# A change to a kernel

A Trainium2 kernel in raw Bass. Each change is traced through the code before it is run; then its result is given, and at the end why.

## The inputs

The reference program's inputs, by name, type and shape:

~~~text
L0_attn_x: float32 [8, 256, 256]
L0_attn_Wq: float32 [256, 2048]
L0_attn_Wk: float32 [256, 512]
L0_attn_Wv: float32 [256, 512]
L0_attn_Wo: float32 [2048, 256]
L0_ffn_Wr: float32 [8, 256]
L0_ffn_Wg: float32 [8, 176, 256]
L0_ffn_Wu: float32 [8, 176, 256]
L0_ffn_Wd: float32 [8, 256, 176]
L0_ffn_Wsg: float32 [352, 256]
L0_ffn_Wsu: float32 [352, 256]
L0_ffn_Wsd: float32 [256, 352]
L0_c: float32 [8, 256]
L0_wmod: float32 [256, 1536]
L1_attn_wq_codes: float32 [256, 2048]
L1_attn_wq_scales: float32 [8, 2048]
L1_attn_bq: float32 [2048]
L1_attn_wk_codes: float32 [256, 2048]
L1_attn_wk_scales: float32 [8, 2048]
L1_attn_bk: float32 [2048]
L1_attn_wv_codes: float32 [256, 2048]
L1_attn_wv_scales: float32 [8, 2048]
L1_attn_bv: float32 [2048]
L1_attn_wo_codes: float32 [2048, 256]
L1_attn_wo_scales: float32 [64, 256]
L1_attn_bo: float32 [256]
L1_ffn_router_w: float32 [8, 256]
L1_ffn_down_w: float32 [8, 16, 256]
L1_ffn_up_w: float32 [8, 256, 16]
L1_c: float32 [8, 256]
L1_wmod: float32 [256, 1536]
~~~

## The kernel

This version passes the check below. Parts that the changes do not touch are left out, as marked.

~~~python
from contextlib import ExitStack
import concourse.bass as bass
from concourse import mybir
from concourse.alu_op_type import AluOpType as ALU
F32 = mybir.dt.float32
F32R = mybir.dt.float32r
U32 = mybir.dt.uint32
ACT = mybir.ActivationFunctionType
AX = mybir.AxisListType
P = 128
B, S, D = 8, 256, 256
TOK = 2 * S
NP = B // 2
NT = TOK // P
NC = D // P
# ... lines 16 to 28 left out
SA, CA, GA, SB, CB, GB = range(6)
PASSES = ((1, 0), (0, 1), (0, 0))
PIECE = 512
# ... lines 32 to 50 left out
class NormSems:
    def __init__(self, sem, name, residual=True, norm=True):
        self.residual = residual
        if residual:
            self.scaled = sem(name + "_branch_scaled")
            self.back = sem(name + "_branch_turned")
            self.x_new = sem(name + "_x_new")
        if not norm:
            return
        self.mod = sem(name + "_mod_copied")
# ... lines 61 to 64 left out
        self.xhat = sem(name + "_xhat")
# ... lines 66 to 70 left out
def scale_branch(act, s, p, y_of, gate, bias, ys, batches=2):
    for c in range(NC):
        for b in range(batches):
            kw = {} if bias is None else {"bias": bias[:, c, b:b + 1]}
            act.activation(ys[:, c, b * S:(b + 1) * S], y_of(c, b), ACT.Identity,
                           scale=gate[:, c, b:b + 1], **kw).then_inc(s.scaled, 1)
# ... lines 77 to 82 left out
def turn_branch(pe, s, p, ys, ident, banks):
    pe.wait_ge(s.scaled, p * 4 + 4)
    for half in range(2):
        turn_half(pe, s, half, ys, ident, banks[half])
def add_half(dve, s, p, half, x, bank):
    dve.wait_ge(s.back, p * 2 + (half + 1))
    xs = x[:, 2 * half:2 * half + 2, :].rearrange("p t d -> p (t d)")
    dve.tensor_tensor(xs, xs, bank[:, :], ALU.add).then_inc(s.x_new, 1)
def add_branch(dve, s, p, x, banks):
    for half in range(2):
        add_half(dve, s, p, half, x, banks[half])
def norm_stats(dve, s, p, x, tmp):
    if s.residual:
        hold(dve, s.x_new, p * 2 + 2, s.passed)
    for t in range(NT):
        dve.bn_stats(tmp.stats[:, t, :], x[:, t, :]).then_inc(s.stats, 1)
    hold(dve, s.stats, p * 4 + 4, s.passed)
    for t in range(NT):
        dve.bn_aggr(tmp.mv[:, t, :], tmp.stats[:, t, :]).then_inc(s.aggr, 1)
    dve.wait_ge(s.aggr, p * 4 + 4)
    dve.tensor_scalar(tmp.var[:, :], tmp.mv[:, :, 1], EPS, None, ALU.add).then_inc(s.var, 1)
# ... lines 104 to 106 left out
def norm_scale(dve, s, p, x, tmp):
    dve.wait_ge(s.rstd, p + 1)
    for t in range(NT):
        dve.tensor_scalar(tmp.xhat[:, t, :], x[:, t, :], tmp.mv[:, t, 0:1], tmp.rstd[:, t:t + 1],
                          ALU.subtract, ALU.mult).then_inc(s.xhat, 1)
def norm_dve(dve, s, p, x, tmp):
    norm_stats(dve, s, p, x, tmp)
    norm_scale(dve, s, p, x, tmp)
def turn_chunk(pe, s, c, tmp, ident, bank):
    for t in range(NT):
        mm = pe.transpose(bank[:, t * P:(t + 1) * P], tmp.xhat[:, t, c * P:(c + 1) * P], ident[:, :])
    mm.then_inc(s.turned, 1)
def turn_norm(pe, s, p, tmp, ident, banks):
    pe.wait_ge(s.xhat, p * 4 + 4)
    for c in range(NC):
        turn_chunk(pe, s, c, tmp, ident, banks[c])
def modulate_chunk(act, s, p, c, shift, scale1, tmp, bank):
    act.wait_ge(s.turned, p * 2 + (c + 1))
    for b in range(2):
        act.activation(tmp.h[:, c, b * S:(b + 1) * S], bank[:, b * S:(b + 1) * S],
                       ACT.Identity, bias=shift[:, c, b:b + 1],
                       scale=scale1[:, c, b:b + 1]).then_inc(s.h, 1)
def modulate(act, s, p, shift, scale1, tmp, banks):
    for c in range(NC):
        modulate_chunk(act, s, p, c, shift, scale1, tmp, banks[c])
def split_chunk(dve, s, p, c, tmp, hT):
    hold(dve, s.h, p * 4 + (2 * c + 2), s.passed)
    dve.tensor_copy(hT[:, 0, c, :], tmp.h[:, c, :]).then_inc(s.hi, 1)
# ... lines 135 to 137 left out
def split_h(dve, s, p, tmp, hT):
    for c in range(NC):
        split_chunk(dve, s, p, c, tmp, hT)
def copy_mod(dve, s, p, mod, cur):
    dve.tensor_copy(cur[:, :, :], mod[:, :, bass.ds(p * 2, 2)]).then_inc(s.mod, 1)
# ... lines 143 to 148 left out
        self.xhat = sb("xhat", [P, NT, D])
        self.h = sb("h_full", [P, NC, TOK])
def kinds(cur, kind):
    return cur[:, kind * NC:(kind + 1) * NC, :]
# ... lines 153 to 235 left out
def ge(eng, sem, value):
    if not isinstance(value, int) or value > 0:
        eng.wait_ge(sem, value)
def hold(eng, sem, value, passed):
    eng.wait_ge(sem, value)
    eng.sem_inc(passed)
def turns(pair):
    return (pair + 1) % 2 if isinstance(pair, int) else pair - 1
def other(pair):
    return pair % 2 if isinstance(pair, int) else pair * -1 + 2
def has(pair, by):
    return not isinstance(pair, int) or 0 <= pair + by < NP
def over_pairs(eng, group, body):
    body(group, 0)
    with eng.Fori(1, NP - 1) as p:
        body(group, p)
    body(group, NP - 1)
# ... lines 253 to 259 left out
class Attention:
    def __init__(self, nc, ctx, held, layer, nq, nk, vcols, score_cols):
        def sb(n, shape, dt=F32):
            return ctx.enter_context(nc.sbuf_tensor(f"a{layer}_{n}", shape, dt))
        def sem(n):
            held.append(nc.alloc_semaphore(f"a{layer}_{n}"))
            return held[-1]
# ... lines 267 to 286 left out
        self.sb, self.sem = sb, sem
# ... lines 288 to 411 left out
def attention0(nc, held, wbuf, h_dram, w_dram, yacc, bank, const):
# ... lines 413 to 417 left out
    b_q, b_k, b_s, b_t, b_o, b_y = bank[0], bank[1], bank[2:4], bank[4], bank[5], bank[6:8]
# ... lines 419 to 424 left out
    with ExitStack() as ctx:
        a = Attention(nc, ctx, held, 0, HG, 2, HD, cols)
        hT = a.sb("hT", [P, 2, NC, TOK], F32R)
# ... lines 428 to 434 left out
        def _(sp):
# ... lines 436 to 448 left out
        def _(pe):
# ... lines 450 to 483 left out
            def body(group, pair):
# ... lines 485 to 524 left out
        def _(act):
# ... lines 526 to 541 left out
            def body(group, pair):
# ... lines 543 to 579 left out
        def _(dve):
# ... lines 581 to 587 left out
            def turn_hi(turn, dst, reader):
                ge(dve, a.s_mm, reader)
# ... lines 590 to 598 left out
            def k_hi(group, pair, buf):
                step = step_of(group, pair)
                turn_hi(k_turn(step), a.kT[:, buf, 0, :], (step - 1) * HG * 2)
            def body(group, pair):
                step = step_of(group, pair)
                nxt, prev = after(group, pair), before(group, pair)
                for h in range(HG):
# ... lines 606 to 615 left out
                    if h == 2 and nxt is not None:
                        k_hi(*nxt, other(pair))
# ... lines 618 to 638 left out
                    if h == 1 and prev is not None:
                        a.take_sums(dve, step_of(*prev), *prev, yacc, b_y)
                    a.probs_lo(dve, n, 1, b_t, cols)
            k_direct(0, 0)
            k_hi(0, 0, turns(0))
# ... lines 644 to 650 left out
            for group in range(NG):
                over_pairs(dve, group, body)
            a.out_lo(dve, slot_of(last_slot), HG - 1, b_o, None)
            a.take_sums(dve, NG * NP - 1, NG - 1, NP - 1, yacc, b_y)
        @block.gpsimd
        def _(pool):
            def rotate(turn, sin, dst):
                pool.wait_ge(rot_half, turn * 2 + 2)
                for i in range(2):
                    half = turned[:, i * S:(i + 1) * S]
# ... lines 661 to 664 left out
                ge(pool, rot_lo, turn)
# ... lines 666 to 672 left out
            def k(group, pair, buf):
                rotate(k_turn(step_of(group, pair)), const.sin_k, a.kT[:, buf, :, :])
            def body(group, pair):
                nxt = after(group, pair)
                q((group, pair, 3))
                if nxt is not None:
                    k(*nxt, other(pair))
                    for h in range(3):
                        q((*nxt, h))
            k(0, 0, turns(0))
            for h in range(3):
                q((0, 0, h))
            for group in range(NG):
                over_pairs(pool, group, body)
def attention1(nc, held, wbuf, hT2, hv, h_dram, w_dram, yacc, bank, const):
# ... lines 688 to 692 left out
    b_qk, b_s, b_t, b_o, b_y = bank[0:2], bank[2:4], bank[4], bank[5], bank[6:8]
# ... lines 694 to 698 left out
    with ExitStack() as ctx:
        a = Attention(nc, ctx, held, 1, 2, 2, HG * HD, cols)
        buf = (a.qT, a.kT)
# ... lines 702 to 706 left out
        def _(sp):
# ... lines 708 to 711 left out
            for it in range(NG * NP):
                if it:
                    sp.wait_ge(a.h_loaded, it * 16)
                ge(sp, a.k_mm, (it - 1) * HG)
                sp.dma_start(hT2[:, turns(it % NP), :, :, :].bitcast(F32).rearrange("p a c t -> p (a c t)"),
                             h_dram[it % NP]).then_inc(a.h_loaded, 16)
                ge(sp, a.v_mm, it * NT)
# ... lines 719 to 721 left out
                if it % NP == 1 and group < NG:
                    ge(sp, a.o_mm, (group - 1) * NP * HG)
                    weights(group)
        @block.tensor
        def _(pe):
            def qk(where, i, turn):
# ... lines 728 to 734 left out
                else:
                    ge(pe, lo_done[i], slot_of(where))
                w_of = (wts.q, wts.k)[i]
                split_matmuls(pe, b_qk[i][:, :],
                              [(lambda hl, c=c: w_of(wbuf[group % 2], hl, c, h),
                                lambda hl, c=c: hT2[:, turn, hl, c, :]) for c in range(NC)]
# ... lines 741 to 765 left out
            def out(where):
                group, pair, h = where
                a.project_out(pe, slot_of(where), h, step_of(group, pair), wts, wbuf[group % 2], b_y)
            def body(group, pair):
                for h in range(HG):
                    n = slot_of((group, pair, h))
                    fetch, head = ahead(group, pair, h, 2), ahead(group, pair, h, 1)
                    last, last2 = back(group, pair, h, 1), back(group, pair, h, 2)
                    turn = turns(pair) if h < 2 else other(pair)
                    if head is not None:
                        scores(head, 0)
                    if fetch is not None:
                        qk(fetch, Q, turn)
                    if last is not None:
                        pv(last)
                    a.turn_probs(pe, n, h, 0, t_parts, b_t, const.ident)
                    if fetch is not None:
                        qk(fetch, K, turn)
                    if head is not None:
                        scores(head, 1)
                    if h == 0:
                        v(group, pair, 0)
                        v(group, pair, 1)
                    if last2 is not None:
                        out(last2)
                    if h == 0:
                        v(group, pair, 2)
                        v(group, pair, 3)
                    a.turn_probs(pe, n, h, 1, t_parts, b_t, const.ident)
            for h in range(2):
                qk((0, 0, h), Q, turns(0))
                qk((0, 0, h), K, turns(0))
            for b in range(2):
                scores(first, b)
            for group in range(NG):
                over_pairs(pe, group, body)
# ... lines 802 to 805 left out
        def _(act):
            def qk(where, i):
                n = slot_of(where)
                act.wait_ge(mm_done[i], n + 1)
                ge(act, a.s_mm, n * 2 - 2)
                act.activation(buf[i][:, where[2] % 2, 0, :], b_qk[i][:, :], ACT.Identity,
                               bias=bias(i, where)).then_inc(hi_done[i], 1)
            def v(step, t):
                act.wait_ge(a.v_mm, step * NT + (t + 1))
                ge(act, a.pv_mm, step * HG * 2)
# ... lines 816 to 818 left out
            def body(group, pair):
                step = step_of(group, pair)
                for h in range(HG):
                    n = slot_of((group, pair, h))
                    fetch, head, last = ahead(group, pair, h, 2), ahead(group, pair, h, 1), back(group, pair, h, 1)
                    if head is not None:
                        exponentials(head, 0)
                    if fetch is not None:
                        qk(fetch, Q)
                    if last is not None:
                        a.out_hi(act, slot_of(last), last[2], b_o, bias(2, last))
                    a.probs_hi(act, n, 0, b_t, cols)
                    if fetch is not None:
                        qk(fetch, K)
                    if head is not None:
                        exponentials(head, 1)
                    if h == 0:
                        for t in range(NT):
                            v(step, t)
                    a.probs_hi(act, n, 1, b_t, cols)
# ... lines 839 to 843 left out
            for group in range(NG):
                over_pairs(act, group, body)
            a.out_hi(act, slot_of(final), HG - 1, b_o, bias(2, final))
        @block.vector
        def _(dve):
            def qk(where, i):
                dve.wait_ge(hi_done[i], slot_of(where) + 1)
                dst = buf[i][:, where[2] % 2, :, :]
# ... lines 852 to 858 left out
            def body(group, pair):
                step = step_of(group, pair)
                for h in range(HG):
                    n = slot_of((group, pair, h))
                    fetch, head, last = ahead(group, pair, h, 2), ahead(group, pair, h, 1), back(group, pair, h, 1)
                    if head is not None:
                        a.maxima(dve, slot_of(head), 0, s_parts, b_s)
                    for b in range(2):
                        a.inverses(dve, n, h, b)
                        a.normalize_dve(dve, n, h, b, s_parts)
                    if fetch is not None:
                        qk(fetch, Q)
                    if last is not None:
                        a.out_lo(dve, slot_of(last), last[2], b_o, bias(2, last))
                    a.probs_lo(dve, n, 0, b_t, cols)
                    if head is not None:
                        a.maxima(dve, slot_of(head), 1, s_parts, b_s)
                    if fetch is not None:
                        qk(fetch, K)
                    if h == 0:
                        for t in range(NT):
                            v(step, t)
                    if h == 1 and before(group, pair) is not None:
                        prev = before(group, pair)
                        a.take_sums(dve, step_of(*prev), *prev, yacc, b_y)
                    a.probs_lo(dve, n, 1, b_t, cols)
# ... lines 885 to 889 left out
            for group in range(NG):
                over_pairs(dve, group, body)
            a.out_lo(dve, slot_of(final), HG - 1, b_o, bias(2, final))
            a.take_sums(dve, NG * NP - 1, NG - 1, NP - 1, yacc, b_y)
STAGES = 3
def piece0(ins, group, i):
# ... lines 896 to 898 left out
    if i == 2:
        return [(at, D, w.rearrange("(c p) n -> p c n", p=P)[:, :, group * HD:(group + 1) * HD])
                for at, w in ((0, wk), (D, wv))]
    h = group * HG + (i - 3) * 2
    return [(0, PIECE, wo[h * HD:(h + 2) * HD, :].rearrange("(h p) n -> p h n", p=P))]
def start(nc, held, ins, persistent, x_all, h_dram, w_dram, bank):
    rb_gu, rb_d, dd, wr, mod, gbo, const = (persistent[k] for k in
                                            ("gu", "down", "small", "routers", "mod", "gbo", "const"))
    with ExitStack() as ctx:
        def sb(n, shape, dt=F32):
            return ctx.enter_context(nc.sbuf_tensor("s_" + n, shape, dt))
        def sem(n):
            held.append(nc.alloc_semaphore("s_" + n))
            return held[-1]
        c_rows = sb("c_rows", [B, 2, D])
        c_silu = sb("c_silu", [B, 2, D])
        c_T = sb("c_T", [P, 2 * NC * B])
        wmod = sb("wmod", [P, NC, 6 * D])
        rows = sb("rows", [3 * HEADS + NC, P])
        r_rows = sb("r_rows", [E, 2, D])
        raw_g = sb("raw_g", [P, NR, D])
        raw_u = sb("raw_u", [P, NR, D])
        raw_d = sb("raw_d", [P, NC, NR * P])
        raw_s = sb("raw_s", [P, 2, NSH, D])
        raw_sd = sb("raw_sd", [P, NC, FS])
        raw_small = sb("raw_small", [P, D])
# ... lines 925 to 930 left out
        hT = sb("hT", [P, 2, NC, TOK], F32R)
        cur = sb("cur", [P, 6 * NC, 2])
        tmp = NormTiles(lambda n, s: sb(n, s))
# ... lines 934 to 948 left out
        SOURCES = [2 if i == 2 else 1 for _, i in PIECES]
        block = ctx.enter_context(nc.Block())
        @block.sync
        def _(sp):
# ... lines 953 to 958 left out
            for i, k in enumerate(("bq", "bk", "bv", "bo")):
# ... lines 960 to 1009 left out
        def _(pe):
# ... lines 1011 to 1066 left out
            with pe.Fori(0, NP) as p:
                turn_norm(pe, n_, p, tmp, const.ident, bank[5:7])
        def weight_parts(n):
# ... lines 1070 to 1074 left out
            if n < 2 * NJ:
                j, w = n - NJ, width(n - NJ)
                return src[0:w, 0:D], [rb_d[0:w, hl, j, :] for hl in range(2)]
            return src[:, :], [dd[:, hl, :] for hl in range(2)]
        @block.scalar
        def _(act):
# ... lines 1081 to 1087 left out
            for n in range(NJ + NJ + 1):
                act.wait_ge(s_wT, n + 1)
                src, (hi, _) = weight_parts(n)
# ... lines 1091 to 1096 left out
            with act.Fori(0, NP) as p:
                modulate(act, n_, p, kinds(cur, SA), kinds(cur, CA), tmp, bank[5:7])
                act.wait_ge(n_.lo, p * 2 + 2)
                act.dma_start(h_dram[p], hT[:, :, :, :].bitcast(F32).rearrange("p a c t -> p (a c t)")
# ... lines 1101 to 1103 left out
        def _(dve):
# ... lines 1105 to 1118 left out
            dve.tensor_copy(mod[:, :, :, :].rearrange("p l k b -> p (l k b)"),
# ... lines 1120 to 1122 left out
            for c_kind, g_kind in ((CA, GA), (CB, GB)):
                scale = mod[:, :, c_kind * NC:(c_kind + 1) * NC, :]
                gate = mod[:, :, g_kind * NC:(g_kind + 1) * NC, :]
# ... lines 1126 to 1139 left out
            for c in range(NC):
                ga1 = mod[:, 1, GA * NC + c, :]
                ins_ = dve.tensor_scalar(gbo[:, c, :], ga1, const.biasT[:, 3 * HEADS + c:3 * HEADS + c + 1],
# ... lines 1143 to 1149 left out
            with dve.Fori(0, NP) as p:
                copy_mod(dve, n_, p, mod[:, 0], cur)
                x = x_all[:, bass.ds(p * NT, NT), :]
                norm_dve(dve, n_, p, x, tmp)
                ge(dve, s_hout, p * 16)
                split_h(dve, n_, p, tmp, hT)
        @block.gpsimd
        def _(pool):
# ... lines 1158 to 1162 left out
            with pool.Fori(0, NP) as p:
                norm_pool(pool, n_, p, tmp, const.minus_half)
def piece1(ins, group, i):
    if i < 6:
        w, c = "qkv"[i // 2], i % 2
        codes, scales = ins[f"L1_attn_w{w}_codes"], ins[f"L1_attn_w{w}_scales"]
        cols = bass.ds(group * PIECE, PIECE)
# ... lines 1170 to 1172 left out
    return ([(k * D, D, codes[bass.ds((first + k) * HD, HD), :]) for k in range(2)],
            [(k * D, D, scales[bass.ds((first + k) * 4, 4), :]) for k in range(2)])
def feed_forward0(nc, held, ins, persistent, spare, yacc, h_dram, w_dram, x_dram, bank):
    gu, down, wr, mod, const = (persistent[k] for k in ("gu", "down", "routers", "mod", "const"))
    PIECES = 8
    with ExitStack() as ctx:
        def sb(n, shape, dt=F32):
            return ctx.enter_context(nc.sbuf_tensor("f0_" + n, shape, dt))
        def sem(n):
            held.append(nc.alloc_semaphore("f0_" + n))
            return held[-1]
        x2 = sb("x", [P, 2, NT, D])
        hT2 = sb("hT", [P, 2, 2, NC, TOK], F32R)
        ys = sb("ys", [P, NC, TOK])
        cur = sb("cur", [P, 6 * NC, 2])
        cur_back = sb("cur_back", [P, 2, 6 * NC, 2])
        tmp = NormTiles(lambda n, s: sb(n, s))
        r = RouterTiles(sb)
        silu = sb("silu", [P, 2, TOK])
        prod = sb("prod", [P, 2, TOK])
        act_hl = sb("act_hl", [P, 2, 2, TOK], F32R)
# ... lines 1194 to 1196 left out
        b_g, b_u, b_w, b_r, b_y = bank[0:2], bank[2:4], bank[4], bank[5], bank[6:8]
        n1, n2 = NormSems(sem, "n1"), NormSems(sem, "n2")
        rs = RouterSems(sem, "r")
        x_in, x_out, h_out = sem("x_loaded"), sem("x_stored"), sem("h_stored")
# ... lines 1201 to 1206 left out
        p_passed, sp_passed = sem("piece_passed"), sem("sp_passed")
# ... lines 1208 to 1210 left out
        def _(sp):
# ... lines 1212 to 1215 left out
            def load_x(p, buf):
                sp.dma_start(x2[:, buf, :, :], ins["L0_attn_x"].rearrange("b s d -> (b s) d").rearrange(
                    "(g t p) d -> g p t d", p=P, t=NT)[p]).then_inc(x_in, 16)
            def store_back(p, buf):
                hold(sp, n2.x_new, p * 2 + 2, sp_passed)
                sp.dma_start(x_dram[p], x2[:, buf, :, :].rearrange("p t d -> p (t d)")).then_inc(x_out, 16)
            def store_h(p, buf):
                hold(sp, n2.lo, p * 2 + 2, sp_passed)
                sp.dma_start(h_dram[p], hT2[:, buf, :, :, :].bitcast(F32).rearrange("p a c t -> p (a c t)")
                             ).then_inc(h_out, 16)
            def body(_, p):
                for i in range(PIECES):
                    if i >= 2:
                        sp.wait_ge(p_lo, p * PIECES + i - 1)
                    code_src, scale_src = piece1(ins, p, i)
                    for at, size, src in code_src:
                        sp.dma_start(codes[:, i % 2, at:at + size], src).then_inc(p_in[i % 2], 16)
                    for at, size, src in scale_src:
                        for k in range(4):
                            sp.dma_start(scales[32 * k:32 * k + 32, i % 2, at:at + size],
                                         src[k:k + 1, :].broadcast_to([32, size])).then_inc(p_in[i % 2], 16)
                    if i:
                        store_piece(p, i - 1)
                    if i == 4 and has(p, -1):
                        store_back(p - 1, other(p))
                    if i == 5 and has(p, 1):
                        if has(p, -1):
                            hold(sp, x_out, p * 16, sp_passed)
                            hold(sp, n2.xhat, p * 4, sp_passed)
                        load_x(p + 1, other(p))
                store_piece(p, PIECES - 1)
                if has(p, -1):
                    store_h(p - 1, other(p))
            load_x(0, turns(0))
            over_pairs(sp, 0, body)
            store_back(NP - 1, turns(NP - 1))
            store_h(NP - 1, turns(NP - 1))
            sp.wait_ge(h_out, 16 * NP)
            sp.wait_ge(x_out, 16 * NP)
# ... lines 1255 to 1257 left out
        def _(pool):
            def body(_, p):
                loads = [0, 0]
                for i in range(PIECES):
                    loads[i % 2] += 5 if i < 6 else 10
                    hold(pool, p_in[i % 2], p * (LOADS * 16) + loads[i % 2] * 16, p_passed)
                    w, s_ = codes[:, i % 2, :], scales[:, i % 2, :]
                    if i < 2:
                        pool.tensor_scalar(s_, s_, SCALE, 1.0, ALU.mult, ALU.mult).then_inc(p_hi, 1)
                        pool.wait_ge(p_hi, p * (PIECES + 2) + 2 * i + 1)
                    ge(pool, p_out[i % 2], p * (PIECES // 2 * 16) + i // 2 * 16)
                    pool.tensor_tensor(split[:, i % 2, 0, :], w, s_, ALU.mult).then_inc(p_hi, 1)
                    pool.wait_ge(p_hi, p * (PIECES + 2) + (2 * i + 2 if i < 2 else i + 3))
                    pool.tensor_tensor(w, w, s_, ALU.mult).then_inc(p_w, 1)
                    pool.wait_ge(p_w, p * PIECES + i + 1)
                    pool.tensor_tensor(split[:, i % 2, 1, :], w, split[:, i % 2, 0, :].bitcast(F32),
                                       ALU.subtract).then_inc(p_lo, 1)
                    if i == 3 and has(p, -1):
                        norm_pool(pool, n2, p - 1, tmp, const.minus_half)
                if has(p, 1):
                    norm_pool(pool, n1, p + 1, tmp, const.minus_half)
            norm_pool(pool, n1, 0, tmp, const.minus_half)
            over_pairs(pool, 0, body)
            norm_pool(pool, n2, NP - 1, tmp, const.minus_half)
        @block.tensor
        def _(pe):
            def side(k, p):
                if has(p, -1):
                    q = p - 1
                    if k == 3:
                        pe.wait_ge(n2.scaled, q * 4 + 4)
                        turn_half(pe, n2, 0, ys, const.ident, b_r)
                    if k == 4:
                        pe.wait_ge(n2.x_new, q * 2 + 1)
                        turn_half(pe, n2, 1, ys, const.ident, b_r)
                    if k == 6:
                        pe.wait_ge(n2.xhat, q * 4 + 4)
                        turn_chunk(pe, n2, 0, tmp, const.ident, b_r)
                    if k == 7:
                        pe.wait_ge(n2.h, q * 4 + 2)
                        turn_chunk(pe, n2, 1, tmp, const.ident, b_r)
                if has(p, 1):
                    q = p + 1
                    if k == 8:
                        if has(p, -1):
                            pe.wait_ge(n2.h, p * 4)
                        pe.wait_ge(n1.scaled, q * 4 + 4)
                        turn_half(pe, n1, 0, ys, const.ident, b_r)
                    if k == 10:
                        pe.wait_ge(n1.x_new, q * 2 + 1)
                        turn_half(pe, n1, 1, ys, const.ident, b_r)
                    if k == 12:
                        pe.wait_ge(n1.xhat, q * 4 + 4)
                        turn_chunk(pe, n1, 0, tmp, const.ident, b_r)
                    if k == 13:
                        pe.wait_ge(n1.h, q * 4 + 2)
                        turn_chunk(pe, n1, 1, tmp, const.ident, b_r)
            def body(_, p):
                hT = hT2[:, turns(p), :, :, :]
                pe.wait_ge(n1.lo, p * 2 + 2)
                router_logits(pe, rs, hT, wr[:, 0], b_r)
                for k in range(NJ + 2):
                    if k < NJ:
                        j, w = CHUNKS[k], width(CHUNKS[k])
                        ge(pe, mul_done, p * NJ + (k - 1))
                        for i, bk in ((0, b_g[k % 2]), (2, b_u[k % 2])):
                            mm = split_matmuls(pe, bk[0:w, :], [
                                (lambda hl, c=c, i=i: gu[:, j, hl, i + c, 0:w], lambda hl, c=c: hT[:, hl, c, :])
                                for c in range(NC)])
                        mm.then_inc(gu_mm, 1)
                        if k == 0:
                            router_logits_turn(pe, rs, p, r, const.ident, b_w)
                        if k == NSH - 1:
                            router_turn(pe, rs, p, r, const.ident, b_r)
                        if k >= NSH:
# ... lines 1333 to 1336 left out
                            pe.matmul(b_w[:, :], const.sel_r[:, j * P:(j + 1) * P], r.wT[:, :],
                                      start=True, stop=True).then_inc(w_mm, 1)
                    if k >= 2:
                        j, w = CHUNKS[k - 2], width(CHUNKS[k - 2])
                        pe.wait_ge(a_lo, p * NJ + (k - 1))
                        if k == 2 and has(p, -1):
                            pe.wait_ge(n2.scaled, p * 4)
                        for c in range(NC):
                            for i, (a, m) in enumerate(PASSES):
                                mm = pe.matmul(b_y[c][:, :], down[0:w, a, j, c * P:(c + 1) * P],
# ... lines 1347 to 1350 left out
            turn_branch(pe, n1, 0, ys, const.ident, b_g)
            turn_norm(pe, n1, 0, tmp, const.ident, b_u)
            over_pairs(pe, 0, body)
            turn_branch(pe, n2, NP - 1, ys, const.ident, b_g)
            turn_norm(pe, n2, NP - 1, tmp, const.ident, b_u)
        @block.scalar
        def _(act):
            def back_scale(q):
                act.wait_ge(n2.mod, q * 2 + 2)
                act.wait_ge(y_mm, q * NJ + NJ)
                scale_branch(act, n2, q, lambda c, b: b_y[c][:, b * S:(b + 1) * S],
                             kinds(cur_back[:, 0], GB), None, ys)
            def front_scale(q):
                act.wait_ge(n1.mod, q + 1)
                scale_branch(act, n1, q, lambda c, b: yacc[:, c, bass.ds(q * TOK + b * S, S)],
                             kinds(cur, GA), None, ys)
            def side(k, p):
                if has(p, -1) and k in (6, 7):
                    modulate_chunk(act, n2, p - 1, k - 6, kinds(cur_back[:, 1], SA), kinds(cur_back[:, 1], CA),
                                   tmp, b_r)
                if has(p, 1):
                    if k == 7:
                        front_scale(p + 1)
                    if k in (12, 13):
                        modulate_chunk(act, n1, p + 1, k - 12, kinds(cur, SB), kinds(cur, CB), tmp, b_r)
            def body(_, p):
                if has(p, -1):
                    back_scale(p - 1)
                router_logits_copy(act, rs, p, r, b_r)
                for k in range(NJ + 1):
                    if k < NJ:
                        w = width(CHUNKS[k])
                        act.wait_ge(gu_mm, p * NJ + (k + 1))
                        act.activation(silu[0:w, k % 2, :], b_g[k % 2][0:w, :], ACT.Silu).then_inc(silu_done, 1)
                    if k:
                        w = width(CHUNKS[k - 1])
                        act.wait_ge(mul_done, p * NJ + k)
                        if k - 1 >= NSH:
                            act.wait_ge(gated, p * NR + (k - NSH))
                        ge(act, y_mm, p * NJ + (k - 2))
                        act.activation(act_hl[0:w, (k - 1) % 2, 0, :], prod[0:w, (k - 1) % 2, :],
                                       ACT.Identity).then_inc(a_hi, 1)
                    if k == 0:
                        router_exp(act, rs, p, r)
                    if k == NSH - 1:
                        router_copy(act, rs, p, r, b_r)
                    side(k, p)
            front_scale(0)
            modulate(act, n1, 0, kinds(cur, SB), kinds(cur, CB), tmp, b_u)
            over_pairs(act, 0, body)
            back_scale(NP - 1)
            modulate(act, n2, NP - 1, kinds(cur_back[:, 1], SA), kinds(cur_back[:, 1], CA), tmp, b_u)
        @block.vector
        def _(dve):
            def back_mod(q):
                for l in range(2):
                    copy_mod(dve, n2, q, mod[:, l], cur_back[:, l])
            def side(k, p):
                if has(p, -1):
                    q, x = p - 1, x2[:, other(p), :, :]
                    if k == 3:
                        add_half(dve, n2, q, 0, x, b_r)
                    if k == 4:
                        add_half(dve, n2, q, 1, x, b_r)
                        norm_stats(dve, n2, q, x, tmp)
                    if k == 5:
                        norm_scale(dve, n2, q, x, tmp)
                    if k in (7, 8):
                        split_chunk(dve, n2, q, k - 7, tmp, hT2[:, other(p), :, :, :])
                if has(p, 1):
                    q, x = p + 1, x2[:, other(p), :, :]
                    if k == 6:
                        copy_mod(dve, n1, q, mod[:, 0], cur)
                    if k == 9:
                        dve.wait_ge(x_in, q * 16 + 16)
                        add_half(dve, n1, q, 0, x, b_r)
                    if k == 10:
                        add_half(dve, n1, q, 1, x, b_r)
                        norm_stats(dve, n1, q, x, tmp)
                    if k == 11:
                        norm_scale(dve, n1, q, x, tmp)
                    if k == 13:
                        ge(dve, h_out, p * 16)
                        for c in range(NC):
                            split_chunk(dve, n1, q, c, tmp, hT2[:, other(p), :, :, :])
            def body(_, p):
                if has(p, -1):
                    back_mod(p - 1)
                router_shift(dve, rs, p, r, b_w)
                for k in range(NJ):
                    w = width(CHUNKS[k])
                    pr = prod[0:w, k % 2, :]
                    dve.wait_ge(silu_done, p * NJ + (k + 1))
                    ge(dve, a_hi, p * NJ + (k - 1))
                    dve.tensor_tensor(pr, b_u[k % 2][0:w, :], silu[0:w, k % 2, :], ALU.mult).then_inc(mul_done, 1)
                    if k == 1:
                        router_weights(dve, rs, p, r, const.iota8)
                    if k >= NSH:
                        dve.wait_ge(mul_done, p * NJ + (k + 1))
                        dve.wait_ge(w_mm, p * NR + (k - NSH + 1))
                        dve.tensor_tensor(pr, b_w[0:w, :], pr, ALU.mult).then_inc(gated, 1)
                    dve.wait_ge(a_hi, p * NJ + (k + 1))
                    dve.tensor_tensor(act_hl[0:w, k % 2, 1, :], pr, act_hl[0:w, k % 2, 0, :].bitcast(F32),
                                      ALU.subtract).then_inc(a_lo, 1)
                    side(k, p)
            copy_mod(dve, n1, 0, mod[:, 0], cur)
            dve.wait_ge(x_in, 16)
            x = x2[:, turns(0), :, :]
            add_branch(dve, n1, 0, x, b_g)
            norm_dve(dve, n1, 0, x, tmp)
            split_h(dve, n1, 0, tmp, hT2[:, turns(0), :, :, :])
            over_pairs(dve, 0, body)
            back_mod(NP - 1)
            x = x2[:, turns(NP - 1), :, :]
            add_branch(dve, n2, NP - 1, x, b_g)
            norm_dve(dve, n2, NP - 1, x, tmp)
            split_h(dve, n2, NP - 1, tmp, hT2[:, turns(NP - 1), :, :, :])
def feed_forward1(nc, held, persistent, yacc, x_dram, out, bank):
    small, wr, mod, gbo, const = (persistent[k] for k in ("small", "routers", "mod", "gbo", "const"))
    with ExitStack() as ctx:
        def sb(n, shape, dt=F32):
            return ctx.enter_context(nc.sbuf_tensor("f1_" + n, shape, dt))
# ... lines 1473 to 1503 stand in the diff
            with pool.Fori(0, NP) as p:
# ... lines 1505 to 1520 stand in the diff
                pe.wait_ge(a_lo, p + 1)
                for c in range(NC):
# ... lines 1523 to 1564 stand in the diff
        self.ident_r = sb("ident_r", [P, P], F32R)
        self.mask_r = sb("mask_r", [P, P], F32R)
        self.sel_r = sb("sel_r", [2 * E, (NR + 1) * P], F32R)
        self.cos_q, self.sin_q = sb("cos_q", [P, S]), sb("sin_q", [P, S])
        self.cos_k, self.sin_k = sb("cos_k", [P, S]), sb("sin_k", [P, S])
        self.iota8 = sb("iota8", [P, E])
        self.minus_half = sb("minus_half", [P, NT])
        self.biasT = sb("biasT", [P, 3 * HEADS + NC])
def release(nc, held):
    nc.clear_and_free_semaphores(held)
    nc.all_engine_barrier()
def program(nc, ins, out):
    def dram(name, shape):
        return nc.dram_tensor(name, shape, F32, kind="Internal").ap()
    h0_dram, h1_dram = dram("h0", [NP, P, 2 * NC * TOK]), dram("h1", [NP, P, 2 * NC * TOK])
    w0_dram, w1_dram = dram("w0", [NG, P, 5 * 2 * PIECE]), dram("w1", [NG, P, 8 * 2 * PIECE])
    x_dram = dram("x2", [NP, P, NT * D])
    with ExitStack() as ctx:
        def sb(n, shape, dt=F32):
            return ctx.enter_context(nc.sbuf_tensor(n, shape, dt))
        bank = [ctx.enter_context(nc.psum_tensor(f"bank{i}", [P, 512], F32)) for i in range(8)]
        rb = sb("ff_weights", [P, NJ * 8 * P + 2 * NJ * D], F32R)
        persistent = {
            "gu": rb[:, 0:NJ * 8 * P].rearrange("p (j a i w) -> p j a i w", j=NJ, a=2, i=4),
            "down": rb[:, NJ * 8 * P:NJ * 8 * P + 2 * NJ * D].rearrange("p (a j d) -> p a j d", a=2, j=NJ),
            "small": sb("ff1_weights", [P, 2, 4 * P], F32R),
            "routers": sb("routers", [P, 2, 2, NC * E], F32R),
            "mod": sb("mod", [P, 2, 6 * NC, B]),
            "gbo": sb("gbo", [P, NC, B]),
            "const": Constants(sb),
        }
        yacc = sb("yacc", [P, NC, NP * TOK])
        x_all = yacc[:, :, :].rearrange("p c t -> p (c t)").rearrange("p (t d) -> p t d", d=D)
        routers = persistent["routers"][:, :, :, :].rearrange("p l a (c e) -> p l a c e", c=NC)
        held = []
        start(nc, held, ins, persistent, x_all, h0_dram, w0_dram, bank)
        release(nc, held)
        persistent["routers"] = routers
        ra = sb("attn_weights", [P, 2 * 5 * 2 * PIECE], F32R)
        def pieces(t, at, n):
            return t[:, at:at + n * 2 * PIECE].rearrange("p (n a w) -> p n a w", n=n, a=2)
        const = persistent["const"]
        held = []
        attention0(nc, held, [pieces(ra, 0, 5), pieces(ra, 5 * 2 * PIECE, 5)], h0_dram, w0_dram, yacc, bank, const)
        release(nc, held)
        held = []
        feed_forward0(nc, held, ins, persistent, ra[:, 8 * 2 * PIECE:10 * 2 * PIECE], yacc, h1_dram, w1_dram, x_dram, bank)
        release(nc, held)
        held = []
        hv = ra[:, 8 * 2 * PIECE:10 * 2 * PIECE].rearrange("p (a c t) -> p a c t", a=2, c=NC)
        hT2 = rb[:, 8 * 2 * PIECE:12 * 2 * PIECE].rearrange("p (i a c t) -> p i a c t", i=2, a=2, c=NC)
        attention1(nc, held, [pieces(ra, 0, 8), pieces(rb, 0, 8)], hT2, hv, h1_dram, w1_dram, yacc, bank, const)
        release(nc, held)
        held = []
        feed_forward1(nc, held, persistent, yacc, x_dram, out, bank)
        release(nc, held)
# ... lines 1621 to 1626 left out
def tables():
# ... lines 1628 to 1631 left out
    angle = (inv_freq[:, None] * np.arange(S, dtype=f)[None, :]).astype(f)
    cos, sin = np.cos(angle).astype(f), np.sin(angle).astype(f)
    cos, sin = np.concatenate([cos, cos]), np.concatenate([-sin, sin])
    assert cos.shape == (2 * half, S)
# ... lines 1636 to 1645 left out
def kernel(**inputs):
# ... lines 1647 to 1656 left out
    out = nc.dram_tensor("out_0", (B, S, D), F32, kind="ExternalOutput").ap()
# ... lines 1658 to 1660 left out
~~~

## The check

Each version is built for the chip and then run in the instruction-level simulator with its race detector on. The run must end, and the outputs must be finite and agree with the reference within bounds. A version can fail by a data race, a semaphore race, a deadlock, NaN or inf, wrong values, a read of memory that it has not written, or a refusal by the build. The simulator fills memory that was never written with NaN and refuses most reads of bytes that still belong to an earlier tile.

## Change 1, to the kernel above

~~~diff
--- before.py
+++ after.py
@@ -1473,31 +1473,37 @@
         def sem(n):
             held.append(nc.alloc_semaphore("f1_" + n))
             return held[-1]
-        x = sb("x", [P, NT, D])
-        ys = sb("ys", [P, NC, TOK])
-        hT = sb("hT", [P, 2, NC, TOK], F32R)
-        cur = sb("cur", [P, 6 * NC, 2])
+        x2 = sb("x", [P, 2, NT, D])
+        hT2 = sb("hT", [P, 2, 2, NC, TOK], F32R)
+        ys, ys_back = sb("ys", [P, NC, TOK]), sb("ys_back", [P, NC, TOK])
+        cur, cur_back = sb("cur", [P, 6 * NC, 2]), sb("cur_back", [P, 6 * NC, 2])
         bo = sb("bo", [P, NC, 2])
         tmp = NormTiles(lambda n, s: sb(n, s))
         r = RouterTiles(sb)
         silu = sb("silu", [P, TOK])
         act_hl = sb("act_hl", [P, 2, TOK], F32R)
-        b_h, b_w, b_r, b_y = bank[4], bank[1], bank[5], bank[6:8]
+        b_turn, b_norm, b_w, b_h, b_r, b_y = bank[0:2], bank[2], bank[3], bank[4], bank[5], bank[6:8]
         n1, n2 = NormSems(sem, "n1"), NormSems(sem, "n2", norm=False)
         rs = RouterSems(sem, "r")
         x_in, x_out = sem("x_loaded"), sem("x_stored")
         d_mm, w_mm, y_mm = sem("down_mm"), sem("w_mm"), sem("y_mm")
         silu_done, gated, a_hi, a_lo = sem("silu"), sem("gated"), sem("a_hi"), sem("a_lo")
-        bo_done = sem("bo")
+        bo_done, back_mod, sp_passed = sem("bo"), sem("back_mod"), sem("sp_passed")
         block = ctx.enter_context(nc.Block())
         @block.sync
         def _(sp):
-            with sp.Fori(0, NP) as p:
-                ge(sp, x_out, p * 16)
-                sp.dma_start(x[:, :, :].rearrange("p t d -> p (t d)"), x_dram[p]).then_inc(x_in, 16)
-                sp.wait_ge(n2.x_new, p * 2 + 2)
+            def load(p, buf):
+                sp.dma_start(x2[:, buf, :, :].rearrange("p t d -> p (t d)"), x_dram[p]).then_inc(x_in, 16)
+            def body(_, p):
+                if has(p, 1):
+                    if has(p, -1):
+                        hold(sp, x_out, p * 16, sp_passed)
+                    load(p + 1, other(p))
+                hold(sp, n2.x_new, p * 2 + 2, sp_passed)
                 sp.dma_start(out.rearrange("b s d -> (b s) d").rearrange("(g t p) d -> g p t d", p=P, t=NT)[p],
-                             x[:, :, :]).then_inc(x_out, 16)
+                             x2[:, turns(p), :, :]).then_inc(x_out, 16)
+            load(0, turns(0))
+            over_pairs(sp, 0, body)
             sp.wait_ge(x_out, 16 * NP)
         @block.gpsimd
         def _(pool):
@@ -1505,16 +1511,28 @@
                 norm_pool(pool, n1, p, tmp, const.minus_half)
         @block.tensor
         def _(pe):
-            with pe.Fori(0, NP) as p:
-                turn_branch(pe, n1, p, ys, const.ident, bank[0:2])
-                turn_norm(pe, n1, p, tmp, const.ident, bank[2:4])
+            def norm_chunk(q, c):
+                if c == 0:
+                    pe.wait_ge(n1.xhat, q * 4 + 4)
+                else:
+                    pe.wait_ge(n1.h, q * 4 + 2)
+                turn_chunk(pe, n1, c, tmp, const.ident, b_norm)
+            def body(_, p):
+                hT = hT2[:, turns(p), :, :, :]
                 pe.wait_ge(n1.lo, p * 2 + 2)
                 router_logits(pe, rs, hT, wr[:, 1], b_r)
                 split_matmuls(pe, b_h[:, :], [(lambda hl, c=c: small[:, hl, c * P:(c + 1) * P],
                                                lambda hl, c=c: hT[:, hl, c, :]) for c in range(NC)]
                               ).then_inc(d_mm, 1)
+                if has(p, 1):
+                    ge(pe, n2.x_new, p * 2)
+                    turn_branch(pe, n1, p + 1, ys, const.ident, b_turn)
                 router_logits_turn(pe, rs, p, r, const.ident, b_w)
+                if has(p, 1):
+                    norm_chunk(p + 1, 0)
                 router_turn(pe, rs, p, r, const.ident, b_r)
+                if has(p, 1):
+                    norm_chunk(p + 1, 1)
                 pe.wait_ge(rs.wT, p + 1)
                 pe.matmul(b_w[:, :], const.sel_r[:, NR * P:(NR + 1) * P], r.wT[:, :],
                           start=True, stop=True).then_inc(w_mm, 1)
@@ -1523,42 +1541,75 @@
                     mm = split_matmuls(pe, b_y[c][:, :], [(lambda hl: small[:, hl, (NC + c) * P:(NC + c + 1) * P],
                                                            lambda hl: act_hl[:, hl, :])])
                 mm.then_inc(y_mm, 1)
-                turn_branch(pe, n2, p, ys, const.ident, bank[0:2])
+                turn_branch(pe, n2, p, ys_back, const.ident, b_turn)
+            turn_branch(pe, n1, 0, ys, const.ident, b_turn)
+            norm_chunk(0, 0)
+            norm_chunk(0, 1)
+            over_pairs(pe, 0, body)
         @block.scalar
         def _(act):
-            with act.Fori(0, NP) as p:
-                act.wait_ge(n1.mod, p + 1)
-                act.wait_ge(bo_done, p + 1)
-                scale_branch(act, n1, p, lambda c, b: yacc[:, c, bass.ds(p * TOK + b * S, S)],
+            def front_scale(q):
+                act.wait_ge(n1.mod, q + 1)
+                act.wait_ge(bo_done, q + 1)
+                scale_branch(act, n1, q, lambda c, b: yacc[:, c, bass.ds(q * TOK + b * S, S)],
                              kinds(cur, GA), bo, ys)
-                modulate(act, n1, p, kinds(cur, SB), kinds(cur, CB), tmp, bank[2:4])
+            def front_modulate(q):
+                for c in range(NC):
+                    modulate_chunk(act, n1, q, c, kinds(cur, SB), kinds(cur, CB), tmp, b_norm)
+            def body(_, p):
                 router_logits_copy(act, rs, p, r, b_r)
+                if has(p, 1):
+                    front_scale(p + 1)
                 router_exp(act, rs, p, r)
                 act.wait_ge(d_mm, p + 1)
                 act.activation(silu[:, :], b_h[:, :], ACT.Silu).then_inc(silu_done, 1)
+                if has(p, 1):
+                    front_modulate(p + 1)
                 router_copy(act, rs, p, r, b_r)
                 act.wait_ge(gated, p + 1)
                 act.activation(act_hl[:, 0, :], silu[:, :], ACT.Identity).then_inc(a_hi, 1)
+                act.wait_ge(back_mod, p + 1)
                 act.wait_ge(y_mm, p + 1)
-                scale_branch(act, n2, p, lambda c, b: b_y[c][:, b * S:(b + 1) * S], kinds(cur, GB), None, ys)
+                scale_branch(act, n2, p, lambda c, b: b_y[c][:, b * S:(b + 1) * S], kinds(cur_back, GB), None,
+                             ys_back)
+            front_scale(0)
+            front_modulate(0)
+            over_pairs(act, 0, body)
         @block.vector
         def _(dve):
-            with dve.Fori(0, NP) as p:
-                copy_mod(dve, n1, p, mod[:, 1], cur)
-                dve.tensor_copy(bo[:, :, :], gbo[:, :, bass.ds(p * 2, 2)]).then_inc(bo_done, 1)
-                dve.wait_ge(x_in, p * 16 + 16)
-                add_branch(dve, n1, p, x, bank[0:2])
-                norm_dve(dve, n1, p, x, tmp)
-                split_h(dve, n1, p, tmp, hT)
+            def front_mod(q):
+                copy_mod(dve, n1, q, mod[:, 1], cur)
+                dve.tensor_copy(bo[:, :, :], gbo[:, :, bass.ds(q * 2, 2)]).then_inc(bo_done, 1)
+            def front_add(q, x):
+                dve.wait_ge(x_in, q * 16 + 16)
+                add_branch(dve, n1, q, x, b_turn)
+                norm_stats(dve, n1, q, x, tmp)
+            def body(_, p):
+                x, x_next = x2[:, turns(p), :, :], x2[:, other(p), :, :]
+                if has(p, 1):
+                    front_mod(p + 1)
+                dve.tensor_copy(cur_back[:, :, :], mod[:, 1, :, bass.ds(p * 2, 2)]).then_inc(back_mod, 1)
+                if has(p, 1):
+                    front_add(p + 1, x_next)
                 router_shift(dve, rs, p, r, b_w)
+                if has(p, 1):
+                    norm_scale(dve, n1, p + 1, x_next, tmp)
                 router_weights(dve, rs, p, r, const.iota8)
+                if has(p, 1):
+                    split_h(dve, n1, p + 1, tmp, hT2[:, other(p), :, :, :])
                 dve.wait_ge(silu_done, p + 1)
                 dve.wait_ge(w_mm, p + 1)
                 dve.tensor_tensor(silu[:, :], b_w[:, :], silu[:, :], ALU.mult).then_inc(gated, 1)
                 dve.wait_ge(a_hi, p + 1)
                 dve.tensor_tensor(act_hl[:, 1, :], silu[:, :], act_hl[:, 0, :].bitcast(F32),
                                   ALU.subtract).then_inc(a_lo, 1)
-                add_branch(dve, n2, p, x, bank[0:2])
+                add_branch(dve, n2, p, x, b_turn)
+            x = x2[:, turns(0), :, :]
+            front_mod(0)
+            front_add(0, x)
+            norm_scale(dve, n1, 0, x, tmp)
+            split_h(dve, n1, 0, tmp, hT2[:, turns(0), :, :, :])
+            over_pairs(dve, 0, body)
 class Constants:
     def __init__(self, sb):
         self.ident = sb("ident", [P, P])
~~~

### Trace

1. The diff hunk by hunk.
 - Tiles: `x2` and `hT2` get two buffers, and `ys_back` and `cur_back` are new. `b_turn` is banks 0-1, `b_norm` bank 2, `b_w` bank 3 (was 1). `b_h`, `b_r` and `b_y` stay at 4, 5, 6-7. New semaphores are `back_mod` and `sp_passed`.
 - SP: the loop becomes `load(0)`, then bodies that load pair p+1 and store pair p.
 - PE: `norm_chunk`, with the next pair's turns placed among the router steps of pair p.
 - ACT: `front_scale` and `front_modulate` for p+1, and the back scale reads `cur_back` and writes `ys_back`.
 - DVE: `front_mod`, `front_add`, `norm_scale` and `split_h` for p+1, a copy to `cur_back`, then the back add.

2. Buffer indices. `turns(0)=1`, the register pairs give `turns(1)=0` and `turns(2)=1`, and `turns(3)=0`. `other(0)=0`, `other(1)=1`, `other(2)=0`. So `other(p)=turns(p+1)` on every trip. `has(3,1)` is false, so pair 4 is never touched.

3. Space. `x2` takes 2·4·256·4 = 8 KiB, `hT2` 16 KiB, and `ys` with `ys_back` 8 KiB. `feed_forward0` holds equal `x2` and `hT2`, plus `ys`, 8 KiB of `silu` and `prod`, 8 KiB of `act_hl` and its code buffers. Here `silu` is 2 KiB and `act_hl` 4 KiB. The same persistent tiles stand under both stages, so the growth stays below a size that already fits.

4. Bank 2, `b_norm`. Could chunk 1 overwrite chunk 0 while ACT reads it? `pe.wait_ge(n1.h, q * 4 + 2)` asks for both chunk 0 activations: 2 for q=0, 6 for q=1, 14 for q=3. Could chunk 0 of p+1 overwrite chunk 1 of p? The PE body first waits `n1.lo, p * 2 + 2`, which follows DVE's hold on `n1.h` at p*4+4. Both questions close.

5. Banks 0-1, `b_turn`. The n1 turn of p+1 waits `n2.x_new` at p*2: 0 is skipped for p=0, and 2 at p=1 covers the add for pair 0. The n2 turn of p waits `n2.scaled`, which follows `y_mm`, hence `a_lo`, hence DVE's `front_add(p+1)` earlier on its queue with `hold(dve, s.x_new, ...)` in `norm_stats`. The reads of the n1 turn are over by then.

6. Small tiles. `cur` and `bo` are rewritten by `front_mod(p+1)`. Their ACT readers for p were followed by DVE's own waits on `n1.back` and `n1.h` in the previous trip. `cur_back` is rewritten after the previous `add_branch` waited `n2.back`, which follows `n2.scaled`. ACT reads it only after `back_mod >= p+1`. `ys` and `ys_back` are rewritten after the PE turn that read them: ACT for `ys` has passed `router_logits_copy`, whose producer stands later on PE than that turn. All are written before their first read.

7. Normalisation tiles. `tmp.h` for p+1 is written after the logits of p, which PE begins only with `n1.lo` complete. `tmp.xhat` for p+1 is written after DVE has held `n1.h` at p*4+4, past PE's reads. `hT2[other(p)]` held pair p-1, whose readers ended before `a_lo` of p-1.

8. Could the interleaving deadlock? For p=0:
 - ACT copies the logits and scales pair 1, for which DVE has already issued `front_mod(1)`.
 - PE turns the branch, then turns the logits. DVE adds, takes the statistics and shifts.
 - DVE's `norm_scale(1)` precedes `router_weights`. PE needs `n1.xhat=8` for chunk 0, then the router weights for `router_turn`.
 - ACT does `router_exp`, then silu, then modulates chunk 0, and blocks on chunk 1. PE reaches it after `router_turn`, which needs only DVE's weights and the finished exponentials.
 - Then `router_copy`, `w_mm`, `gated`, `a_hi`, `a_lo` and `y_mm` follow in line.
 No cycle is visible. The bodies of the router helpers are left out, so their exact waits are not printed.

9. SP and `x_in`. The old loop issued `load(p)` only after `ge(sp, x_out, p * 16)`. Between two loads stood `sp.wait_ge(n2.x_new, p * 2 + 2)`, itself behind DVE's use of the earlier load, so one load at a time was in flight. The new prologue runs `load(0, 1)`, which increments `x_in` by 16. `body(0, 0)` then finds `has(0, 1)` true and `has(0, -1)` false, so the hold is skipped and `load(1, 0)` is issued at once, on the same `x_in`.
 DVE's first use is `dve.wait_ge(x_in, q * 16 + 16)` with q=0, the value 16. Can increments of load 1 help meet 16? The Trainium skill's DMA page says each engine that a DMA uses posts a +1 as its own share lands. It says two DMAs in flight on one semaphore can therefore fill the first one's count early. Load 0 could have posted 12 and load 1 4, and the wait passes while four engines' share of `x2[:, 1]` is missing.

10. Does any other line order load 1 after the wait for load 0? SP has no wait between the two DMAs. The first SP wait is the hold on `n2.x_new >= 2`, after both. Issue on one queue does not help, since that page states that completion is not FIFO per issuing engine. The separate destination buffers do not help either, as the count is shared.
 `feed_forward0` differs. Its second `load_x` stands at i==5, behind `p_lo` waits. The pool posts `p_lo` only after `norm_pool(pool, n1, 0, ...)`, which follows DVE's `x_in` wait. `attention1` likewise waits `a.h_loaded` at it*16 before the next load. The question stays open as a fault.

11. Later trips. `body(1)` holds `x_out >= 16`, store 0, which follows `n2.x_new=2`. DVE reached that after waiting `x_in >= 32` in its `body(0)`, so load 2 is alone in flight, into buffer 1 with store 0 complete. `body(2)` is the same with 32 and 48. The last two stores can overlap on `x_out`, but the only wait after both is 64, the total, so it is unambiguous.

12. Weighing. The compute-side reuse of banks and tiles closes. The one fault is the prologue pair of loads on `x_in`, met at DVE's first `front_add`. It stands in the program on every schedule as an ambiguous wait: 16 can be met by increments of either DMA. The matching data hazard on `x2[:, 1]` is a consequence of it, and a data race report is the second choice. The forecast is that the detector reports a semaphore race.

Verdict before the run: it fails with a semaphore race (chance of passing: 8 in 100).

### Result

The version failed with a semaphore race.

~~~text
SemaphoreRace: DVE (I-20556) waits for semaphore $128 f1_x_loaded >= 16, which can be met by SP (I-20120) (incremented it to 16) and also by SP (I-20121) (incremented it to 32): on hardware the wait may pass after either.
~~~

## Trying a fix

Steps 9 and 10 found it. `f1_x_loaded` is `x_in`; I-20120 and I-20121 are `load(0, turns(0))` and the first body's `load(p + 1, other(p))`, raising it to 16 and 32. I-20556 is DVE's wait in `front_add(0, x)`. SP must see 16 before issuing the second load.

~~~diff
--- before.py
+++ after.py
@@ -1504,4 +1504,5 @@
                              x2[:, turns(p), :, :]).then_inc(x_out, 16)
             load(0, turns(0))
+            sp.wait_ge(x_in, 16)
             over_pairs(sp, 0, body)
             sp.wait_ge(x_out, 16 * NP)
~~~

With SP waiting for 16, all increments of load 1 come after those that DVE's wait counts, so that wait is unambiguous. Loads 2 and 3 already follow DVE's waits for 32 and 48 through `n2.x_new` and `x_out`. The new wait needs only load 0, which depends on no other engine, so it adds no deadlock. What remains is a second fault hidden by the first, most likely around the left-out router helpers; a pass is likelier. Chance of passing: 85 in 100.

The patched version passed the check.

The run confirms that SP's single wait for 16 ends the semaphore race and that no second failure shows under the check; the patched version was not run on a chip. The patch cures the fault: load 1 now starts only after load 0 has landed. It gives up the overlap of those two loads and keeps the rest of the prefetch. One semaphore per buffer of `x2` would also separate the counts.

## Why change 1 failed

The deciding rule is that a wait for at least a DMA's count is safe from another DMA's increment that it did not count only where that increment is ordered after the wait, or after the increments that it counted. The Trainium skill's DMA page gives the hardware reason, and reports stale partitions seen on trn2 in a test program, so this kernel could read stale data on a chip too; it was not run there. Before the change, `sp.wait_ge(n2.x_new, p * 2 + 2)` put each later load after DVE's wait for the earlier one.

The trace in hindsight. The forecast before the first run was right, and by the real cause. Steps 9 and 10 decided it.

Step 8 rests on router helpers whose bodies are left out, and step 10's account of `feed_forward0` rests on the unprinted body of `norm_pool`. The patched version keeps all the compute-side lines, so its pass settles step 8's deadlock doubt and the reuse doubts of steps 4 to 7 for the simulator only. Step 11 is borne out as well: the patched version adds a wait before load 1 alone, and the later loads pass as the change wrote them.

To carry over. When a single-buffered DMA load becomes a prefetch into two buffers, run the prologue and first trip by hand and look for what orders each later load on one semaphore after the reader's wait for the earlier load, or after the earlier load's own increments: separate destination buffers do not separate a shared count. The hold behind `has(p, -1)` could not have helped on the first trip even without its guard, since its count `p * 16` is 0 there; the ordering was lost when the load moved ahead of the `n2.x_new` wait.
